# A change to a kernel

A Trainium2 kernel in Tile for eight cores. Each change is traced through the code before it is run; then its result is given, and at the end why.

## The inputs

From the reference program:

~~~python
kernel_name = 'mk_xattn_ffn_d1_seqx_r4_22b2cf'
~~~

The reference program's inputs, by name, type and shape, before any split over the cores:

~~~text
x: bfloat16 [16, 256, 256]
ctx_1024: bfloat16 [16, 120, 256]
L0_xattn_Wq: bfloat16 [256, 256]
L0_xattn_bq: bfloat16 [256]
L0_xattn_Wk: bfloat16 [256, 256]
L0_xattn_bk: bfloat16 [256]
L0_xattn_Wv: bfloat16 [256, 256]
L0_xattn_bv: bfloat16 [256]
L0_ffn_Wr: bfloat16 [8, 256]
L0_ffn_br: bfloat16 [8]
L0_ffn_W1: bfloat16 [8, 1024, 256]
L0_ffn_b1: bfloat16 [8, 1024]
L0_ffn_W2: bfloat16 [8, 256, 1024]
L0_ffn_b2: bfloat16 [8, 256]
L0_ffn_ln_w: bfloat16 [256]
L0_ffn_ln_b: bfloat16 [256]
~~~

## The kernel

This version passes the check below.

~~~python
import concourse.bass as bass
import concourse.tile as tile
from concourse import mybir
from concourse.libnrt import PhysicalAddress, get_dma_mask_from_physical, logical_to_physical_core_id
from concourse.masks import make_identity, make_upper_triangular
BF = mybir.dt.bfloat16
F16 = mybir.dt.float16
F32 = mybir.dt.float32
I32 = mybir.dt.int32
U32 = mybir.dt.uint32
AF = mybir.ActivationFunctionType
ALU = mybir.AluOpType
AX = mybir.AxisListType
PSUM = bass.MemoryType.PSUM
ENG = mybir.EngineType
NT = 4
E = 8
S = 120
NTOK = 512
TB = 256
NB = 4
CHECKED = "counts and offsets of a one-hot matrix over 512 slots"
LNEXP = "natural_log_exp_and_others"
def input_shard_spec():
    eight = ("core_a", "core_b", "hbm")
    return {"x": (eight, None, None), "ctx_1024": (eight, None, None)}
def kernel(tc, ins, outs):
    nc = tc.nc
    pe, act, dve, pool, sp = nc.tensor, nc.scalar, nc.vector, nc.gpsimd, nc.sync
    x = ins["x"][:, :, :].flatten_outer_dims()
    ctx = ins["ctx_1024"][:, :, :].flatten_outer_dims()
    out = outs[0][:, :, :].flatten_outer_dims()
    with tc.tile_pool(name="c", bufs=1) as cp, tc.tile_pool(name="wk", bufs=4) as wk, \
            tc.tile_pool(name="pf", bufs=2, space=PSUM) as pf, \
            tc.tile_pool(name="pj", bufs=1, space=PSUM) as pj, \
            tc.tile_pool(name="p1", bufs=3, space=PSUM) as p1, \
            tc.tile_pool(name="p2", bufs=2, space=PSUM) as p2:
        def T(shape, dt, name):
            return cp.tile(shape, dt, name=name)
        def P(shape, dt=F32, pool=pf, name="pf"):
            return pool.tile(shape, dt, name=name)
        def P1(shape, dt=F32):
            return p1.tile(shape, dt, name="p1")
        def P2(shape, dt=F32):
            return p2.tile(shape, dt, name="p2")
        act.preload_act_table_set(LNEXP)
        hot = T([128, 512], BF, "hot")
        dve.memset(hot[:], 0.5)
        eps = {}
        for j, v in enumerate((1e-5, 1e-12)):
            eps[v] = T([128, 1], F32, f"eps{j}")
            dve.memset(eps[v][:], v)
        def rsqrt(o, i, e):
            act.activation(o, i, AF.Ln, bias=eps[e][:])
            act.activation(o, o, AF.Exp, scale=-0.5)
        ctxT = T([128, 2, 240], BF, "ctxT")
        wvT = T([128, 2, 256], BF, "wvT")
        xT = T([128, 2, 512], BF, "xT")
        w1t = [T([128, 2, 1024], BF, f"w1t{e}") for e in range(E)]
        w2t = [T([128, 8, 256], BF, f"w2t{e}") for e in range(E)]
        xt = T([128, NT, 256], BF, "xt")
        wq = T([128, 2, 256], BF, "wq")
        wkk = T([128, 2, 256], BF, "wkk")
        vecs = T([98, 128], BF, "vecs")
        rows = T([1, 2, 256], BF, "rows")
        lnw = T([128, 256], BF, "lnw")
        lnb = T([128, 256], BF, "lnb")
        bqc = T([128, 2], BF, "bqc")
        act.dma_start(out=wq[:], in_=ins["L0_xattn_Wq"][:, :].rearrange("(c p) d -> p c d", p=128))
        sp.dma_start_transpose(out=ctxT[:], in_=ctx)
        act.dma_start(out=wkk[:], in_=ins["L0_xattn_Wk"][:, :].rearrange("(c p) d -> p c d", p=128))
        sp.dma_start_transpose(out=xT[:], in_=x)
        for b in range(2):
            act.dma_start(out=xt[:, 2 * b:2 * b + 2, :].rearrange("p j d -> p (j d)"), in_=x[256 * b:256 * b + 256, :].rearrange("(p j) d -> p (j d)", j=2))
        sp.dma_start_transpose(out=wvT[:], in_=ins["L0_xattn_Wv"][:, :])
        pool.dma_start(out=bqc[:], in_=ins["L0_xattn_bq"][:].rearrange("(c p) -> p c", p=128))
        idb = T([128, 128], BF, "idb")
        make_identity(nc, idb[:])
        pool.dma_start(out=rows[:, 0, :], in_=ins["L0_xattn_bv"][:].unsqueeze(0))
        pool.dma_start(out=vecs[64:66, :], in_=ins["L0_xattn_bq"][:].rearrange("(c p) -> c p", p=128))
        pool.dma_start(out=vecs[82:98, :], in_=ins["L0_ffn_Wr"][:, :].rearrange("e (c p) -> (e c) p", p=128))
        pool.dma_start(out=vecs[66:82, :], in_=ins["L0_ffn_b2"][:, :].rearrange("e (c p) -> (e c) p", p=128))
        pool.dma_start(out=vecs[0:64, :], in_=ins["L0_ffn_b1"][:, :].rearrange("e (c p) -> (e c) p", p=128))
        pool.dma_start(out=rows[:, 1, 0:8], in_=ins["L0_ffn_br"][:].unsqueeze(0))
        pool.dma_start(out=lnw[:], in_=ins["L0_ffn_ln_w"][:].unsqueeze(0).broadcast_to([128, 256]))
        pool.dma_start(out=lnb[:], in_=ins["L0_ffn_ln_b"][:].unsqueeze(0).broadcast_to([128, 256]))
        for e in range(E):
            sp.dma_start_transpose(out=w1t[e][:], in_=ins["L0_ffn_W1"][e])
            sp.dma_start_transpose(out=w2t[e][:], in_=ins["L0_ffn_W2"][e])
        idh = T([128, 128], F16, "idh")
        make_identity(nc, idh[:])
        ustr = T([128, 128], F16, "ustr")
        make_upper_triangular(nc, ustr[:], val=1.0, diag=False)
        ones = T([128, 128], F16, "ones")
        dve.memset(ones[:], 1.0)
        onesr = T([1, 256], BF, "onesr")
        dve.memset(onesr[:], 1.0)
        zero8 = T([128, 8], F32, "zero8")
        dve.memset(zero8[:], 0.0)
        iota = T([128, 512], F16, "iota")
        pool.iota(iota[:], pattern=[[1, 512]], base=0, channel_multiplier=0, allow_small_or_imprecise_dtypes=True)
        iota8 = T([128, 8], F32, "iota8")
        pool.iota(iota8[:], pattern=[[1, 8]], base=0, channel_multiplier=0, allow_small_or_imprecise_dtypes=True)
        info = T([128, NT, 2, 2], F16, "info")
        for i in range(NT):
            for j in range(2):
                pool.iota(info[:, i, j, 0:1], pattern=[[0, 1]], base=128 * (i % 2), channel_multiplier=1, allow_small_or_imprecise_dtypes=True)
        yr = [T([128, 2, NTOK], BF, f"yr{e}") for e in range(E)]
        xg = [T([128, 2, 512 + TB], BF, f"xg{b}") for b in range(2)]
        yT = [T([128, 2, 512 + TB], BF, f"yT{b}") for b in range(2)]
        for b in range(2):
            pool.memset(xg[b][:, :, 512:], 0.0)
        for e in range(E):
            pool.memset(yr[e][:], 0.0)
        mv1 = T([128, NT, 2], F32, "mv1")
        rstd1 = T([128, NT], F32, "rstd1")
        x1 = T([128, NT, 256], F32, "x1")
        xn = T([128, NT, 256], F16, "xn")
        mv2 = T([128, NT, 2], F32, "mv2")
        rstd2 = T([128, NT], F32, "rstd2")
        nmr2 = T([128, NT], F32, "nmr2")
        sc = T([128, NT, S], F32, "sc")
        nm = T([128, NT], F32, "nm")
        prb = T([128, NT, S], BF, "prb")
        sm = T([128, NT], F32, "sm")
        rs1 = T([128, NT], F32, "rs1")
        pts = T([S, NT, 128], BF, "pts")
        xnT = T([128, NT, 2, 128], F16, "xnT")
        vals = T([128, NT, 8], F32, "vals")
        idx = T([128, NT, 8], U32, "idx")
        eq = T([128, 2, NT, 8], F32, "eq")
        msk = T([128, NT, 8], F16, "msk")
        base = T([128, NT, 8], F32, "base")
        tmp = T([128, 2, NT, 8], F32, "tmp")
        sl = T([128, 2, NT], F32, "sl")
        cnt = T([128, 2, 8], F32, "cnt")
        inc = T([128, 2, 8], F32, "inc")
        off = T([128, 2, 8], F32, "off")
        oh = [[T([128, 512], F16, f"oh{c}{i}") for i in range(NT)] for c in range(2)]
        dist = T([128, 512], F16, "dist")
        one1 = T([128, 1], F32, "one1")
        dve.memset(one1[:], 1.0)
        wqs = T([128, 2], F32, "wqs")
        junk = T([128, 256], BF, "junk")
        wqc = T([128, 2, 256], BF, "wqc")
        at = T([128, 2, 256], BF, "at")
        gk = T([128, 2, 240], BF, "gk")
        uc = T([128, 2], F32, "uc")
        ub = T([128, 2, 128], BF, "ub")
        vp = [T([S, 256], BF, f"vp{b}") for b in range(2)]
        cb = T([128, 240], F32, "cb")
        vcol = T([128, 98], F32, "vcol")
        wrT = T([128, 2, 8], F16, "wrT")
        brh = T([1, 8], F16, "brh")
        meta = T([1, 8, 4], I32, "meta")
        nts = T([1, 8], F32, "nts")
        dd, ex, den = (T([128, NT], F32, n) for n in ("dd", "ex", "den"))
        si = [T([128, NB, 2], F32, f"si{b}") for b in range(2)]
        C = [[T([128, TB], F16, f"C{b}{k}") for k in range(NB)] for b in range(2)]
        cold = pj.tile([128, 512], F32, name="cold")
        def heat(n, w=512):
            for _ in range(n):
                pe.matmul(cold[:, 0:w], lhsT=hot[:, 0:128], rhs=hot[:, 0:w], start=True, stop=True)
        def keys():
            act.activation(junk[:], wq[:, 0, :], AF.Copy, accum_out=wqs[:, 0:1])
            dve.tensor_reduce(out=wqs[:, 1:2], in_=wq[:, 1, :], axis=AX.X, op=ALU.add)
            for c in (1, 0):
                dve.tensor_scalar(out=wqc[:, c, :], in0=wq[:, c, :], scalar1=256.0, scalar2=wqs[:, c:c + 1], op0=ALU.mult, op1=ALU.subtract)
            pa = [P([128, 256]) for c in range(2)]
            for c in range(2):
                for k in (1, 0):
                    pe.matmul(pa[c][:], lhsT=wkk[:, k, c * 128:(c + 1) * 128], rhs=wqc[:, k, :], start=k == 1, stop=k == 0)
                act.mul(at[:, c, :], pa[c][:], 1.0 / 4096)
            ups = P2([128, 2])
            for c in range(2):
                for k in range(2):
                    pe.matmul(ups[:, c:c + 1], lhsT=wkk[:, k, c * 128:(c + 1) * 128], rhs=bqc[:, k:k + 1], start=k == 0, stop=k == 1)
            pg = [P1([128, 240]) for c in range(2)]
            for c in range(2):
                for k in range(2):
                    pe.matmul(pg[c][:], lhsT=at[:, k, c * 128:(c + 1) * 128], rhs=ctxT[:, k, :], start=k == 0, stop=k == 1)
                act.copy(gk[:, c, :], pg[c][:])
            sts = [wk.tile([128, 6], F32, name="st") for i in range(NT)]
            for i in range(2):
                dve.bn_stats(out=sts[i][:], in_=xt[:, i, :])
            dve.tensor_scalar(out=uc[:], in0=ups[:], scalar1=1.0 / 16, scalar2=None, op0=ALU.mult)
            for i in range(2):
                dve.bn_aggr(out=mv1[:, i, :], in_=sts[i][:])
            for c in range(2):
                dve.tensor_scalar(out=ub[:, c, :], in0=ones[:], scalar1=uc[:, c:c + 1], scalar2=None, op0=ALU.mult)
            pc = P2([128, 240])
            for k in range(2):
                pe.matmul(pc[:], lhsT=ub[:, k, :], rhs=ctxT[:, k, :], start=k == 0, stop=k == 1)
            rsqrt(rstd1[:, 0:2], mv1[:, 0:2, 1], 1e-5)
            dve.bn_stats(out=sts[2][:], in_=xt[:, 2, :])
            dve.tensor_copy(cb[:], pc[:])
            dve.bn_stats(out=sts[3][:], in_=xt[:, 3, :])
            for i in range(2, NT):
                dve.bn_aggr(out=mv1[:, i, :], in_=sts[i][:])
            rsqrt(rstd1[:, 2:4], mv1[:, 2:4, 1], 1e-5)
        def pair(b):
            return (2 * b, 2 * b + 1), slice(2 * b, 2 * b + 2)
        def scores(b):
            ti, bs = pair(b)
            ps = (P1 if b == 0 else P)([128, 2, S])
            for j, i in enumerate(ti):
                for k in range(2):
                    pe.matmul(ps[:, j, :], lhsT=xT[:, k, b * 256 + j:(b + 1) * 256:2], rhs=gk[:, k, b * S:(b + 1) * S], start=k == 0, stop=k == 1)
            for j, i in enumerate(ti):
                dve.scalar_tensor_tensor(out=sc[:, i, :], in0=ps[:, j, :], scalar=rstd1[:, i:i + 1], in1=cb[:, b * S:(b + 1) * S], op0=ALU.mult, op1=ALU.add)
            dve.tensor_reduce(out=nm[:, bs], in_=sc[:, bs, :], axis=AX.X, op=ALU.max, negate=True)
        def softmax(b):
            for i in pair(b)[0]:
                act.activation(prb[:, i, :], sc[:, i, :], AF.Exp, bias=nm[:, i:i + 1], accum_out=sm[:, i:i + 1])
        def values(b):
            ps = P1([128, 256])
            for k in range(2):
                pe.matmul(ps[0:S], lhsT=ctxT[:, k, b * S:(b + 1) * S], rhs=wvT[:, k, :], start=k == 0, stop=False)
            pe.matmul(ps[0:S], lhsT=onesr[:, 0:S], rhs=rows[:, 0, :], start=False, stop=True)
            act.copy(vp[b][:], ps[0:S])
        def columns():
            vps = P2([128, 98], BF)
            pe.transpose(vps[:], vecs[:], idb[0:98, 0:98])
            dve.tensor_copy(vcol[:], vps[:])
            for h in range(2):
                dve.tensor_copy(wrT[:, h, :], vcol[:, 82 + h:98:2])
            dve.tensor_copy(brh[:], rows[:, 1, 0:8])
        po = {}
        def attend(b):
            ti, bs = pair(b)
            pt = P([S, 2, 128], BF)
            for j, i in enumerate(ti):
                pe.transpose(pt[:, j, :], prb[:, i, :], idb[:])
            act.copy(pts[:, bs, :], pt[:])
            heat(2)
            po[b] = P1([128, 2, 256])
            for j, i in enumerate(ti):
                pe.matmul(po[b][:, j, :], lhsT=pts[:, i, :], rhs=vp[b][:], start=True, stop=True)
        def residual(b, only=None):
            ti, bs = pair(b)
            if not only:
                dve.reciprocal(rs1[:, bs], sm[:, bs])
            for j, i in enumerate(ti):
                if only == 1 - j:
                    continue
                dve.scalar_tensor_tensor(out=x1[:, i, :], in0=po[b][:, j, :], scalar=rs1[:, i:i + 1], in1=xt[:, i, :], op0=ALU.mult, op1=ALU.add)
        def stats2(b):
            ti, bs = pair(b)
            sts = [wk.tile([128, 6], F32, name="st") for i in ti]
            for j, i in enumerate(ti):
                dve.bn_stats(out=sts[j][:], in_=x1[:, i, :])
            for j, i in enumerate(ti):
                dve.bn_aggr(out=mv2[:, i, :], in_=sts[j][:])
            rsqrt(rstd2[:, bs], mv2[:, bs, 1], 1e-5)
        def normal(b):
            (a, c), bs = pair(b)
            dve.scalar_tensor_tensor(out=nmr2[:, c:c + 1], in0=mv2[:, c, 0:1], scalar=-1.0, in1=rstd2[:, c:c + 1], op0=ALU.mult, op1=ALU.mult)
            dve.tensor_scalar(out=xn[:, a, :], in0=x1[:, a, :], scalar1=mv2[:, a, 0:1], scalar2=rstd2[:, a:a + 1], op0=ALU.subtract, op1=ALU.mult)
            act.activation(xn[:, c, :], x1[:, c, :], AF.Identity, scale=rstd2[:, c:c + 1], bias=nmr2[:, c:c + 1])
        xp, lp, rk = {}, {}, {}
        def turn(b):
            ti, bs = pair(b)
            xp[b] = [P([128, 2, 128], F16) for j in range(2)]
            for j, i in enumerate(ti):
                for k in range(2):
                    pe.transpose(xp[b][j][:, k, :], xn[:, i, k * 128:(k + 1) * 128], idh[:])
            act.copy(xnT[:, ti[1]], xp[b][1][:])
            dve.tensor_copy(xnT[:, ti[0]], xp[b][0][:])
        def logits(b):
            ti, bs = pair(b)
            lp[b] = P2([128, 2, 8])
            for j, i in enumerate(ti):
                for k in range(2):
                    pe.matmul(lp[b][:, j, :], lhsT=xnT[:, i, k, :], rhs=wrT[:, k, :], start=k == 0, stop=False)
                pe.matmul(lp[b][:, j, :], lhsT=ones[0:1, :], rhs=brh[:], start=False, stop=True)
        def top(b):
            ti, bs = pair(b)
            for j, i in enumerate(ti):
                dve.max(out=vals[:, i, :], in_=lp[b][:, j, :])
            for j, i in enumerate(ti):
                dve.max_index(out=idx[:, i, :], in_max=vals[:, i, :], in_values=lp[b][:, j, :])
        def choose(b):
            ti, bs = pair(b)
            for c in range(2):
                dve.tensor_tensor(out=eq[:, c, bs, :], in0=iota8[:].unsqueeze(1).broadcast_to([128, 2, 8]), in1=idx[:, bs, c:c + 1].broadcast_to([128, 2, 8]), op=ALU.is_equal)
            dve.tensor_tensor(out=msk[:, bs, :], in0=eq[:, 0, bs, :], in1=eq[:, 1, bs, :], op=ALU.add)
            rk[b] = P1([128, 3, 8])
            for j, i in enumerate(ti):
                pe.matmul(rk[b][:, 2, :], lhsT=ones[:], rhs=msk[:, i, :], start=j == 0, stop=j == 1)
            pe.matmul(rk[b][:, 0:2, :], lhsT=ustr[:], rhs=msk[:, bs, :], start=True, stop=False)
            pe.matmul(rk[b][:, 1, :], lhsT=ones[:], rhs=msk[:, 2 * b, :], start=False, stop=True)
        def place(b):
            ti, bs = pair(b)
            dve.tensor_copy(cnt[:, b, :], rk[b][:, 2, :])
            yield
            dve.tensor_tensor_scan(out=inc[:, b, :], data0=cnt[:, b, :], data1=zero8[:], initial=0.0, op0=ALU.add, op1=ALU.add)
            yield
            dve.tensor_tensor(out=off[:, b, :], in0=inc[:, b, :], in1=cnt[:, b, :], op=ALU.subtract)
            yield
            dve.tensor_tensor(out=base[:, bs, :], in0=rk[b][:, 0:2, :], in1=off[:, b, :].unsqueeze(1).broadcast_to([128, 2, 8]), op=ALU.add)
            yield
            dve.tensor_tensor(out=tmp[:, :, bs, :], in0=eq[:, :, bs, :], in1=base[:, bs, :].unsqueeze(1).broadcast_to([128, 2, 2, 8]), op=ALU.mult)
            yield
            dve.tensor_reduce(out=sl[:, :, bs], in_=tmp[:, :, bs, :], axis=AX.X, op=ALU.add)
        def onehot(i, c):
            dve.tensor_scalar(out=oh[c][i][:], in0=iota[:], scalar1=sl[:, c, i:i + 1], scalar2=None, op0=ALU.is_equal)
        gp = {}
        def onehot_act(i, c):
            act.activation(dist[:], iota[:], AF.Abs, scale=-1.0, bias=sl[:, c, i:i + 1])
            act.activation(oh[c][i][:], dist[:], AF.Relu, scale=-1.0, bias=one1[:])
        def gather(b, j, cs=(0, 1)):
            if j == 0 and 0 in cs:
                gp[b] = [(P1 if b == 0 else P)([128, 512]) for k in range(2)]
            i = 2 * b + j
            for c in cs:
                for k in range(2):
                    pe.matmul(gp[b][k][:], lhsT=xn[:, i, k * 128:(k + 1) * 128], rhs=oh[c][i][:], start=j + c == 0, stop=j + c == 2)
        def words(part):
            if part == 0:
                dve.tensor_tensor(out=nts[:], in0=cnt[0:1, 0, :], in1=cnt[0:1, 1, :], op=ALU.add)
                dve.tensor_copy(meta[:, :, 2:4], off[0:1, :, :].rearrange("o b e -> o e b"))
                dve.tensor_scalar(out=meta[:, :, 1], in0=nts[:], scalar1=1.0, scalar2=None, op0=ALU.max)
                return
            dve.tensor_copy(meta[:, :, 0], cnt[0:1, 0, :])
        def loads(q, ap, bounds):
            _, vals = nc.values_load_multi_w_load_instructions(ap, engines=[q.engine], min_val=0, max_val=512, skip_runtime_bounds_check_because=CHECKED)
            return [nc.s_assert_within(v, lo, hi, skip_runtime_bounds_check_because=CHECKED) for v, (lo, hi) in zip(vals, bounds)]
        def sized(q, n, e):
            rg = q.shape_register(e)
            q.move_shape([rg], [[(1, n), (1, 1), (1, 1), (1, 1)]])
            return rg
        rp, ra = [], []
        def sizes(q):
            return loads(q, meta[0:1, :, 1], [(1, NTOK)] * E)
        def widen(q, ns, lst):
            lst.extend(sized(q, n, e) for e, n in enumerate(ns))
        def slots(b, spp, blocks):
            for bk in blocks:
                for z, (i, c) in enumerate((i, c) for i in (2 * b, 2 * b + 1) for c in range(2)):
                    pe.matmul(spp[:, bk, :], lhsT=oh[c][i][:, bk * 128:(bk + 1) * 128], rhs=info[:, i, c, :], start=z == 0, stop=z == 3)
            if blocks[-1] == NB - 1:
                dve.tensor_copy(si[b][:], spp[:])
        def combiner(b):
            for bk in range(NB):
                dve.tensor_scalar(out=C[b][bk][:], in0=iota[:, 0:TB], scalar1=si[b][:, bk, 0:1], scalar2=si[b][:, bk, 1:2], op0=ALU.is_equal, op1=ALU.mult)
        class Unit:
            def __init__(self, e):
                self.e = e
                n0, nt, o0, o1 = loads(dve, meta[0:1, e, :], [(0, TB), (1, NTOK), (0, 512), (0, 512)])
                self.n0, self.o0, self.o1 = n0, o0, o1
                self.rd = sized(dve, nt, e)
                if e < 5:
                    self.pn0, _, self.po0, self.po1 = loads(pool, meta[0:1, e, :], [(0, TB), (1, NTOK), (0, 512), (0, 512)])
                self.h = wk.tile([128, 8, NTOK], BF, name="h", bufs=3)
                self.xe = wk.tile([128, 2, NTOK], BF, name="xe", bufs=4)
            def fill(self, b):
                if b == 0:
                    dve.tensor_copy(self.xe[:, :, 0:TB], xg[0][:, :, bass.ds(self.o0, TB)])
                else:
                    dve.tensor_copy(self.xe[:, :, bass.ds(self.n0, TB)], xg[1][:, :, bass.ds(self.o1, TB)])
            def first(self, f):
                e = self.e
                o = p1.tile([128, NTOK], F32, name="p1")
                for k in range(2):
                    pe.matmul(o[:].shape_from_register(rp[e]), lhsT=w1t[e][:, k, f * 128:(f + 1) * 128], rhs=self.xe[:, k, :].shape_from_register(rp[e]), start=k == 0, stop=k == 1)
                act.activation(self.h[:, f, :].shape_from_register(ra[e]), o[:].shape_from_register(ra[e]), AF.Gelu, bias=vcol[:, e * 8 + f:e * 8 + f + 1])
            def second(self, f):
                e = self.e
                if f == 0:
                    pl, nme = (pf, "pf") if e % 2 == 0 else (p2, "p2")
                    self.ps2 = [pl.tile([128, NTOK], F32, name=nme) for h in range(2)]
                for h in range(2):
                    pe.matmul(self.ps2[h][:].shape_from_register(rp[e]), lhsT=w2t[e][:, f, h * 128:(h + 1) * 128], rhs=self.h[:, f, :].shape_from_register(rp[e]), start=f == 0, stop=f == 7)
                if f < 7:
                    return
                if e == E - 1:
                    act.activation(yr[e][:, 0, :].shape_from_register(ra[e]), self.ps2[0][:].shape_from_register(ra[e]), AF.Identity, bias=vcol[:, 66 + e * 2:67 + e * 2])
                for h in range(1 if e == E - 1 else 0, 2):
                    dve.tensor_scalar(out=yr[e][:, h, :].shape_from_register(self.rd), in0=self.ps2[h][:].shape_from_register(self.rd), scalar1=vcol[:, 66 + e * 2 + h:67 + e * 2 + h], scalar2=None, op0=ALU.add)
                if e == 5:
                    dve.memset(every[0][:, 0, 0:2], 0.0)
                if e < 5:
                    pool.tensor_copy(yT[0][:, :, bass.ds(self.po0, TB)], yr[e][:, :, 0:TB])
                    pool.tensor_copy(yT[1][:, :, bass.ds(self.po1, TB)], yr[e][:, :, bass.ds(self.pn0, TB)])
                else:
                    dve.tensor_copy(yT[0][:, :, bass.ds(self.o0, TB)], yr[e][:, :, 0:TB])
                    dve.tensor_copy(yT[1][:, :, bass.ds(self.o1, TB)], yr[e][:, :, bass.ds(self.n0, TB)])
        fin = T([128, NT, 256], BF, "fin")
        every = [T([128, 8, 256], BF, f"every{i}") for i in range(NT)]
        with tc.manual_schedule(engines={ENG.PE, ENG.Activation, ENG.DVE}):
            warm = T([128, 1], F32, "warm")
            heat(7)
            keys()
            heat(1)
            scores(0)
            values(0)
            softmax(0)
            scores(1)
            values(1)
            columns()
            heat(1)
            attend(0)
            softmax(1)
            attend(1)
            residual(0)
            stats2(0)
            residual(1, 0)
            normal(0)
            residual(1, 1)
            heat(6)
            turn(0)
            logits(0)
            stats2(1)
            top(0)
            heat(4)
            choose(0)
            normal(1)
            p0, q0 = place(0), place(1)
            for _ in range(4):
                next(p0)
            heat(3)
            turn(1)
            logits(1)
            next(p0)
            next(p0, None)
            onehot(0, 0)
            onehot_act(1, 0)
            top(1)
            gather(0, 0, (0,))
            choose(1)
            dve.tensor_tensor(out=dd[:], in0=vals[:, :, 1], in1=vals[:, :, 0], op=ALU.subtract)
            act.activation(ex[:], dd[:], AF.Exp)
            act.activation(warm[:], ex[:, 0:1], AF.Gelu)
            onehot(0, 1)
            for z, _ in enumerate(q0):
                if z == 1:
                    onehot(1, 1)
                if z == 2:
                    words(0)
                if z == 4:
                    words(1)
            gather(0, 0, (1,))
            gather(0, 1)
            npe = sizes(pe)
            widen(act, sizes(act), ra)
            (head,) = loads(act, meta[0:1, 0, 0:1], [(0, TB)])
            for k in range(2):
                act.copy(xg[0][:, k, 0:512], gp[0][k][:])
            for i in (2, 3):
                for c in range(2):
                    onehot(i, c)
            u = Unit(0)
            gather(1, 0)
            gather(1, 1)
            widen(pe, npe, rp)
            u.fill(0)
            dve.tensor_scalar(out=den[:], in0=ex[:], scalar1=1.0, scalar2=None, op0=ALU.add)
            dve.reciprocal(den[:], den[:])
            dve.tensor_copy(info[:, :, 0, 1], den[:])
            dve.tensor_tensor(out=info[:, :, 1, 1], in0=ex[:], in1=den[:], op=ALU.mult)
            dve.tensor_copy(u.xe[:, 0, bass.ds(u.n0, TB)], gp[1][0][:, 0:TB])
            act.copy(u.xe[:, 1, bass.ds(head, TB)], gp[1][1][:, 0:TB])
            for k in range(2):
                (act.copy if k == 0 else dve.tensor_copy)(xg[1][:, k, 0:512], gp[1][k][:])
            for i in range(NT):
                pool.tensor_tensor(out=x1[:, i, :], in0=x1[:, i, :], in1=lnb[:], op=ALU.add)
            slots(0, P2([128, NB, 2]), range(NB))
            units = [u]
            def prepare():
                n = Unit(len(units))
                for b in range(2):
                    n.fill(b)
                units.append(n)
            prepare()
            LAG = 3
            steps = [(e, f) for e in range(E) for f in range(8)]
            for t, (e, f) in enumerate(steps):
                units[e].first(f)
                if t >= LAG:
                    ep, fp = steps[t - LAG]
                    units[ep].second(fp)
                if e == 0:
                    if f < 3:
                        heat(1, 224)
                    if f == 7:
                        spt = pj.tile([128, NB, 2], F32, name="cold")
                if f == (1 if e == 0 else 4) and len(units) < E:
                    prepare()
                if f in (2, 3, 4, 5) and e == 1:
                    slots(1, spt, [f - 2])
                if f == 7 and e in (1, 2):
                    combiner(e - 1)
            for e, f in steps[-LAG:]:
                units[e].second(f)
            act.activation(warm[:], units[-1].h[:, 7, 0:1], AF.Sqrt, scale=0.0, bias=eps[1e-5][:])
            y = [T([128, NB, 256], BF, f"y{b}") for b in range(2)]
            zs = [P([128, 256]) for i in range(2)]
            for i in range(2):
                pe.matmul(zs[i][:], lhsT=idh[:], rhs=xn[:, i, :], start=True, stop=False)
            yp = {(b, q): (P1 if b == 0 else P2)([128, 2, 2, 128], BF) for b in range(2) for q in range(2)}
            for b in range(2):
                for bk in range(NB):
                    for h in range(2):
                        pe.transpose(yp[b, bk // 2][:, bk % 2, h, :], yT[b][:, h, bk * 128:(bk + 1) * 128], idb[:])
            for b in range(2):
                for q in range(2):
                    (act.copy if b == 1 else dve.tensor_copy)(y[b][:, 2 * q:2 * q + 2, :], yp[b, q][:].rearrange("p z a b -> p z (a b)"))
            for i in range(NT):
                b, j = divmod(i, 2)
                if i > 1:
                    zs.append(P1([128, 256]))
                    pe.matmul(zs[i][:], lhsT=idh[:], rhs=xn[:, i, :], start=True, stop=False)
                for bk in range(NB):
                    pe.matmul(zs[i][:], lhsT=C[b][bk][:, j * 128:(j + 1) * 128], rhs=y[b][:, bk, :], start=False, stop=bk == NB - 1)
            mv = [T([128, 2], F32, f"mv3{i}") for i in range(NT)]
            rs = [T([128, 1], F32, f"rs3{i}") for i in range(NT)]
            w = [T([128, 256], F32, f"w{i}") for i in range(NT)]
            def z(i):
                return zs[i][:]
            sums = T([128, NT, 2], F32, "sums")
            zsb = T([128, 2, 256], F32, "zsb")
            nmean = T([128, NT], F32, "nmean")
            def total(i):
                act.activation(zsb[:, i % 2, :], z(i), AF.Identity, accum_out=sums[:, i, 0:1])
            def centre(i):
                dve.tensor_scalar(out=nmean[:, i:i + 1], in0=sums[:, i, 0:1], scalar1=-1.0 / 256, scalar2=None, op0=ALU.mult)
            def spread(i):
                act.activation(junk[:], zsb[:, i % 2, :], AF.Square, bias=nmean[:, i:i + 1], accum_out=sums[:, i, 1:2])
                act.activation(rs[i][:], sums[:, i, 1:2], AF.Sqrt, scale=1.0 / 256, bias=eps[1e-12][:])
            def stats(i):
                st = wk.tile([128, 6], F32, name="st")
                dve.bn_stats(out=st[:], in_=z(i))
                dve.bn_aggr(out=mv[i][:], in_=st[:])
                act.activation(rs[i][:], mv[i][:, 1:2], AF.Sqrt, bias=eps[1e-12][:])
            def scale(i):
                src, mean, op = (z(i), mv[i][:, 0:1], ALU.subtract) if i < 2 else (zsb[:, i % 2, :], nmean[:, i:i + 1], ALU.add)
                dve.scalar_tensor_tensor(out=w[i][:], in0=src, scalar=mean, in1=lnw[:], op0=op, op1=ALU.mult)
            def final(i):
                dve.reciprocal(rs[i][:], rs[i][:])
                dve.scalar_tensor_tensor(out=fin[:, i, :], in0=w[i][:], scalar=rs[i][:], in1=x1[:, i, :], op0=ALU.mult, op1=ALU.add)
            stats(0)
            scale(0)
            total(2)
            final(0)
            total(3)
            stats(1)
            centre(2)
            scale(1)
            spread(2)
            final(1)
            centre(3)
            scale(2)
            spread(3)
            final(2)
            scale(3)
            final(3)
        outv = out.rearrange("(r h p j) d -> h j p r d", r=8, h=2, j=2)
        with tc.collective(replica_groups=[list(range(8))], shared_outs=[t[:] for t in every], sems=NT) as cc:
            for i in range(NT):
                h, j = divmod(i, 2)
                for arm in tc.SwitchCoreId([ENG.Pool, ENG.SP], n=256):
                    rank, nid = arm.logical % 8, arm.node_id_4 & 1
                    phys = [logical_to_physical_core_id(arm.logical - rank + r, nid, trn_type="TRN2") for r in range(8)]
                    masks = [get_dma_mask_from_physical(phys[r], phys[0]) for r in range(8)]
                    if rank:
                        pa = PhysicalAddress.from_phys(phys[0])
                        cc.remote_dma(every[i][:, rank, :], fin[:, i, :], remote_sem=cc.sems[i], pid=pa.pnc, routing_id=pa.rid, dma_engine_mask=masks[rank])
                    else:
                        cc.wait_entry_barrier(synchronizes=[every[i][:]])
                        cc.wait_inc(cc.sems[i], sum(m.bit_count() for m in masks[1:]), acquire=[every[i][:]])
                        sp.dma_start(out=outv[h, j, :, 1:], in_=every[i][:, 1:, :])
                        sp.dma_start(out=outv[h, j, :, 0], in_=fin[:, i, :])
~~~

## The check

Each version is built for the chip and then run in the instruction-level simulator with its race detector on. The run must end, and the outputs must be finite and agree with the reference within bounds. A version can fail by a data race, a semaphore race, a deadlock, NaN or inf, wrong values, a read of memory that it has not written, or a refusal by the build. The simulator fills memory that was never written with NaN and refuses most reads of bytes that still belong to an earlier tile. Tile gives a tile its slot at its first write; tiles of one tag take their slots in the order in which the code first writes them, while other ready work may be reordered; a deadlock over slots is found when the kernel is built.

## Change 1, to the kernel above

~~~diff
--- before.py
+++ after.py
@@ -330,6 +330,9 @@
             q.move_shape([rg], [[(1, n), (1, 1), (1, 1), (1, 1)]])
             return rg
         rp, ra = [], []
+        def placed(q):
+            n0, _, o0, o1 = loads(q, meta[0:1, E - 1, :], [(0, TB), (1, NTOK), (0, 512), (0, 512)])
+            return [(o0, 0), (o1, n0)]
         def sizes(q):
             return loads(q, meta[0:1, :, 1], [(1, NTOK)] * E)
         def widen(q, ns, lst):
@@ -374,8 +377,18 @@
                 if f < 7:
                     return
                 if e == E - 1:
-                    act.activation(yr[e][:, 0, :].shape_from_register(ra[e]), self.ps2[0][:].shape_from_register(ra[e]), AF.Identity, bias=vcol[:, 66 + e * 2:67 + e * 2])
-                for h in range(1 if e == E - 1 else 0, 2):
+                    for b in range(2):
+                        for h, q in ((0, act), (1, dve)):
+                            o, n = (tail[q] if q is act else [(self.o0, 0), (self.o1, self.n0)])[b]
+                            dst = yT[b][:, h, bass.ds(o, TB)]
+                            src = self.ps2[h][:, bass.ds(n, TB)]
+                            bias = vcol[:, 66 + e * 2 + h:67 + e * 2 + h]
+                            if q is act:
+                                act.activation(dst, src, AF.Identity, bias=bias)
+                            else:
+                                dve.tensor_scalar(out=dst, in0=src, scalar1=bias, scalar2=None, op0=ALU.add)
+                    return
+                for h in range(2):
                     dve.tensor_scalar(out=yr[e][:, h, :].shape_from_register(self.rd), in0=self.ps2[h][:].shape_from_register(self.rd), scalar1=vcol[:, 66 + e * 2 + h:67 + e * 2 + h], scalar2=None, op0=ALU.add)
                 if e == 5:
                     dve.memset(every[0][:, 0, 0:2], 0.0)
@@ -389,7 +402,9 @@
         every = [T([128, 8, 256], BF, f"every{i}") for i in range(NT)]
         with tc.manual_schedule(engines={ENG.PE, ENG.Activation, ENG.DVE}):
             warm = T([128, 1], F32, "warm")
-            heat(7)
+            for _ in range(2):
+                pe.matmul(P2([128, 512])[:], lhsT=hot[:, 0:128], rhs=hot[:], start=True, stop=True)
+            heat(5)
             keys()
             heat(1)
             scores(0)
@@ -443,9 +458,10 @@
             gather(0, 1)
             npe = sizes(pe)
             widen(act, sizes(act), ra)
-            (head,) = loads(act, meta[0:1, 0, 0:1], [(0, TB)])
             for k in range(2):
                 act.copy(xg[0][:, k, 0:512], gp[0][k][:])
+            (head,) = loads(act, meta[0:1, 0, 0:1], [(0, TB)])
+            tail = {act: placed(act)}
             for i in (2, 3):
                 for c in range(2):
                     onehot(i, c)
~~~

### Trace

1. The diff, hunk by hunk.
   - `placed(q)`: a helper that loads n0, o0 and o1 of expert 7 from `meta[0:1, E - 1, :]` into registers of engine q.
   - `Unit.second`, e == 7: `yr[7]` is no longer used. For b in 0, 1 ACT (h = 0) and DVE (h = 1) read `self.ps2[h][:, bass.ds(n, TB)]`, add the bias and write `yT[b][:, h, bass.ds(o, TB)]`; then `return`. The row loop becomes `range(2)` for the other experts.
   - Start: `heat(7)` becomes two full-width matmuls into fresh `P2([128, 512])` tiles plus `heat(5)`.
   - `head` is loaded after the two `xg[0]` copies, followed by `tail = {act: placed(act)}`.

2. Names and registers. `tail` is assigned in `kernel` before the unit loop, and `second(7)` of unit 7 runs at the very end, so the closure finds it. `tail[q]` is taken only for ACT; DVE uses `self.o0, self.o1, self.n0`, set in `Unit.__init__` for every e. Does ACT load `meta` before it is written? `words(0)` writes columns 1 to 3 and `words(1)` writes column 0, both inside the `q0` loop, ahead of `gather(0, 0, (1,))` and of the loads. That closes it.

3. Bounds. n lies in 0..256, so n + 256 is at most 512, the width of a ps2 tile. o lies in 0..512, so o + 256 is at most 768, and `yT` has 512 + TB = 768 columns. No access leaves its tensor.

4. Operand legality. ACT and DVE each read fp32 PSUM and write bf16 SBUF; the Trainium skill's PSUM page permits both engines to read PSUM. The bias is a [128, 1] fp32 column of `vcol` at 66 + 14 + h = 80 or 81, inside 98 columns. ps2[0] and ps2[1] are separate live tiles, hence separate banks, so ACT and DVE reading together do not meet in one bank.

5. Ordering over yT. Experts 5 and 6 write `yT` on DVE and experts 0 to 4 on pool; expert 7 writes half 0 on ACT. Can ACT overtake the DVE copy of expert 6, whose 256-column tail spills over expert 7's columns? Both go through the same `yT[b]` tile, and Tile tracks write-after-write between engines and inserts the wait. The transposes that follow read `yT` after those writes in the code. No race follows.

6. Values landing in `yT`. For b = 0, columns o0..o0+n0−1 get the right sums and the rest of the 256 is surplus. Expert 7 is last, so o0 + n0 = 512 for each batch, the sum of 256 tokens times two choices. The surplus falls at 512 and above, which the transposes (`bk * 128` up to 511) never read. For b = 1, source n0.. and destination o1.. likewise place the n1 useful columns first. Useful numbers are therefore right; the question is what the surplus columns read.

7. The surplus in PSUM. For e = 7, `e % 2` is 1, so `self.ps2 = [pl.tile([128, NTOK], F32, name=nme) ...]` takes tag "p2" with two slots. The writers of those tiles are only `pe.matmul(self.ps2[h][:].shape_from_register(rp[e]), ...)` for f = 0..7, and `rp[7]` has width nt = max(n0 + n1, 1). There are 1024 choices over 8 experts, about 128 each, so take n0 = 64, n1 = 64, nt = 128. The tile's columns 0..127 are written; columns 128..511 are not.

8. The reads of step 7's tile. b = 0 reads columns 0..255, of which 128..255 were not written by this tile. b = 1 reads 64..319, of which 128..319 were not. For no gap, n0 + 256 ≤ nt would be needed, that is n1 ≥ 256: every token of batch 1 choosing expert 7. The old code read `self.ps2[0][:].shape_from_register(ra[e])`, exactly nt columns, and took the surplus from `yr[e]`, which `pool.memset(yr[e][:], 0.0)` had filled. That pairing is what the change drops for expert 7.

9. Do the two opening matmuls cover it? `pe.matmul(P2([128, 512])[:], ... rhs=hot[:], ...)` writes 512 finite columns to whichever slot each tile got. Those are different tiles from expert 7's. The same tag is then taken by `ups`, `pc`, `vps`, `lp[b]`, the slots(0) tile and the ps2 pairs of experts 1, 3 and 5 before expert 7 arrives. So columns 128..319 hold the value 64 × 0.5 = 32 or 128 × 0.25 = 32 from the first matmuls (128 × 0.25 is the correct product), or a wider earlier expert's sums. They may be finite, so NaN is not the likely symptom, but the bytes were last written under an earlier tile of the tag. The check says that most reads of bytes that still belong to an earlier tile are refused; a finite value does not meet that rule.

10. The written-bits do not help either. `start=f == 0` clears them for the bank, as the Trainium skill's PSUM page describes for `first_mm`, which leaves the bytes outside the output as old data with clear bits. The later matmuls f = 1..7 set bits only over nt columns, so the surplus stays unowned by this accumulation.

11. Other places. The opening p2 tiles have only PE as accessor, so their release waits on a matmul alone and no slot cycle arises; `hot` is memset first. The moved `head` load still precedes `u.xe[:, 1, bass.ds(head, TB)]`. `yr[7]` keeps its memset with no reader, which is harmless. SBUF and PSUM totals do not grow.

12. Weighing. Addresses, order and useful values hold. What stands is the fixed 256-column read of a PSUM tile written only nt columns wide; with nt near 128 it is met on every schedule, at the end of expert 7. The remaining doubt is whether the opening fill of the banks satisfies the simulator in place of a write by the same tile. The forecast is a refused read of another tile's data.

Verdict before the run: it reads memory that it has not written, or goes out of bounds (chance of passing: 33 in 100).

### Result

The version read memory that it had not written, or went out of bounds.

~~~text
concourse.bass_interp.WorkerFailure: Worker process crashed during simulation: 1 (exit code 1), 2 (exit code 1), 3 (exit code 1), 4 (exit code 1), 5 (exit code 1), 6 (exit code 1), 7 (exit code 1), 8 (exit code 1)
Worker 1 raised RuntimeError: Attempt to read data for psum tensor p2_1284 (id: 107) accessed memory that's potentially conflicting with
- p2_306 (line 45, id: 2)
(The other workers' errors are in this exception's `raised`, and on stderr.)
~~~

## Trying a fix

Step 8 found this read: p2_1284 is likely a ps2 tile of expert 7, read 256 columns wide beyond its nt written ones, and p2_306, id 2, likely one of the opening P2 fills. The tile itself must be written over all 512 columns first.

~~~diff
--- before.py
+++ after.py
@@ -373,4 +373,7 @@
                     pl, nme = (pf, "pf") if e % 2 == 0 else (p2, "p2")
                     self.ps2 = [pl.tile([128, NTOK], F32, name=nme) for h in range(2)]
+                    if e == E - 1:
+                        for h in range(2):
+                            pe.matmul(self.ps2[h][:], lhsT=hot[:, 0:128], rhs=hot[:], start=True, stop=True)
                 for h in range(2):
                     pe.matmul(self.ps2[h][:].shape_from_register(rp[e]), lhsT=w2t[e][:, f, h * 128:(h + 1) * 128], rhs=self.h[:, f, :].shape_from_register(rp[e]), start=f == 0, stop=f == 7)
~~~

Both tiles of expert 7 now own 512 finite columns. The f == 0 matmul has start=True, so it replaces the fill in the nt useful columns; the rest stays 32 and lands at 512 or above in yT. Every later write is PE's in queue order, and no tile or slot is added. The remaining risk is a second fault in the ACT writes to yT that the refused read hid. Chance of passing: 88 in 100.

The patched version passed the check.

The run confirms that a write by the same tile lifts the refusal and that no second fault lay behind it; the patched version was not run on a chip. The patch makes expert 7's own tiles write every column that is read, and keeps the direct writes to yT from PSUM. The filled columns reach no output, with or without the patch, so it only satisfies the check and mends no value that the kernel uses. It costs two more full-width matmuls on PE, one per tile of expert 7.

## Why change 1 failed

The rule comes from the check's text: most reads of bytes that still belong to an earlier tile are refused, and these were, whatever their value. In the kernel at the top the PSUM reads of expert 7 were cut by `ra[e]` or `self.rd` to the columns that its matmuls wrote, and `pool.memset(yr[e][:], 0.0)` covered the surplus.

By the code only the checker objects: the surplus lands in `yT` columns from 512 up, and the transposes stop at 511.

The trace in hindsight. The forecast was right. Steps 7 and 8 decided it. One step needs a correction: step 9 says that columns 128..319 hold 32 or a wider earlier expert's sums, but `pc = P2([128, 240])` is written after the opening matmuls, so columns 128..239 of its slot no longer hold 32 from them. Those values are finite too and belong to another tile, so the forecast does not change.

The message settles the doubt left in step 12: the opening fill does not stand in for a write by the same tile. The patched version passes with the same fill value written by expert 7's own tiles, which bears out step 9, where ownership and not the value was held decisive. The split of 64 and 64 in step 7 was an assumed example; the argument needs only n1 below 256.

To carry over. When a register-sized PSUM read becomes a fixed-width one, compare its columns with those the same tile wrote; values left in the slot by an earlier tile of the tag do not count in this check, even where the surplus is later discarded.
